# A change to a kernel

A Trainium2 kernel in raw Bass. Each change is traced through the code before it is run; then its result is given, and at the end why.

## The inputs

From the reference program:

~~~python
kernel_name = 'mk_conv_preact_d1_conv_nchw512_015b0d'
_drawn_inputs = setup_inputs
def setup_inputs(seed: int = 0):
    np.random.seed(seed)
    _w = jnp.asarray
    def _rec_inputs():
        import jax
        import jax.numpy as jnp
        _gk = jax.random.key(seed)
        x = -0.0001732 + 1 * jax.random.normal(jax.random.fold_in(_gk, 1), (4, 512, 48, 48), jnp.float32)
        return x
    x = _rec_inputs()
    def _L0_conv_setup():
        import jax, jax.numpy as jnp
        import numpy as np
        HEADS = 8
        key = jax.random.key(seed)
        ks = jax.random.split(key, 6)
        b, c, w, h = (4, 512, 48, 48)
        qc, vc = (512, 512)
        s = 1.0 / np.sqrt(c)
        return {'x': jax.random.normal(ks[0], (b, c, w, h), dtype=jnp.float32), 'Wq': jax.random.normal(ks[1], (qc, c), dtype=jnp.float32) * s, 'Wk': jax.random.normal(ks[2], (qc, c), dtype=jnp.float32) * s, 'Wv': jax.random.normal(ks[3], (vc, c), dtype=jnp.float32) * s, 'Wsc': jax.random.normal(ks[4], (vc, c), dtype=jnp.float32) * s, 'gamma': jax.random.normal(ks[5], (1, vc, 1, 1), dtype=jnp.float32)}
    _L0_conv_all = _L0_conv_setup()
    _L0_conv_in = {k: v for k, v in _L0_conv_all.items() if k in ('Wq', 'Wk', 'Wv', 'Wsc', 'gamma', )}
    del _L0_conv_all
    return {
        "x": x,
        "L0_conv_Wq": _L0_conv_in["Wq"],
        "L0_conv_Wk": _L0_conv_in["Wk"],
        "L0_conv_Wv": _L0_conv_in["Wv"],
        "L0_conv_Wsc": _L0_conv_in["Wsc"],
        "L0_conv_gamma": _L0_conv_in["gamma"],
    }
def setup_inputs(seed=0):
    import zlib
    import numpy as np
    out = dict(_drawn_inputs(seed))
    spreads = {}
    factors = {}
    for name, (base, spread) in spreads.items():
        noise = np.random.default_rng([zlib.crc32(name.encode()), seed]).standard_normal(out[name].shape)
        drawn = base * np.exp(spread * noise) if base else spread * noise
        out[name] = jnp.asarray(drawn.astype(out[name].dtype))
    for name, factor in factors.items():
        out[name] = (out[name] * factor).astype(out[name].dtype)
    return out
~~~

## The kernel

This version passes the check below. Parts that the changes do not touch are left out, as marked.

~~~python
from contextlib import ExitStack
import concourse.bass as bass
from concourse import mybir
F32 = mybir.dt.float32
F16 = mybir.dt.float16
BF16 = mybir.dt.bfloat16
ALU = mybir.AluOpType
ACT = mybir.ActivationFunctionType
AX = mybir.AxisListType
P = 128
BATCH, C, N = 4, 512, 48 * 48
HEADS = 8
D = C // HEADS
CT = C // P
BLOCKS = HEADS // 2
CH = 384
NCH = N // CH
QT = CH // P
MT = N // P
V1 = 2 * D + 1
OW = V1 + 1
PB = 3
PAIR = 2 * CH
# ... lines 24 to 27 left out
QS = 8.0
ONE = 256.0
SS = QS * QS
# ... lines 31 to 40 stand in the diff
    with ctx:
        def sb(name, shape, dt):
            return ctx.enter_context(nc.sbuf_tensor(name, shape, dt))
        def sem(name):
            return ctx.enter_context(nc.semaphore(name))
        QK = sb("QK", [P, 2, 2, 4, N], F16)
        QH, KH, QB, KB = (QK[:, :, :, i, :] for i in range(4))
        V = sb("V", [P, MT, HEADS * V1], F16)
        xh = sb("xh", [P, CT, N], F16)
        xl = sb("xl", [P, CT, N], F16)
        WT = sb("WT", [P, 4, 2, CT, C], F16)
        PE32 = sb("PE32", [P, PB, PAIR], F32)
        PLO = sb("PLO", [P, PB, PAIR], F16)
        xr = sb("xr", [P, N], F32)
        gx = sb("gx", [P, CT, CH], F32)
        attn = sb("attn", [P, N], F32)
        Oe = sb("Oe", [P, 2, QT, V1], F32)
        gam = sb("gam", [P, C], F32)
# ... lines 59 to 66 left out
        rc = sb("rc", [P, 2, QT, 1], F32)
        stat = sb("stat", [P, CT, NCH * 6], F32)
        mv = sb("mv", [P, CT, 2], F32)
        gn = sb("gn", [P, 11, CT], F32)
        gn_mean, gn_dev, gn_sq, gn_var, gn_ve, gn_root, gn_r, gn_a, gn_b, gn_rstd, gn_bias = (
            gn[:, i, :] for i in range(11))
        SL = [ctx.enter_context(nc.psum_tensor(f"SL{i}", [P, 2, 512], F32)) for i in range(2)]
        MX = ctx.enter_context(nc.psum_tensor("MX", [P, 2, 512], F32))
# ... lines 75 to 85 stand in the diff
        s_dfree = sem("s_dfree")
        s_score = sem("s_score")
        s_exp = sem("s_exp")
# ... lines 89 to 93 left out
        s_oe = sem("s_oe")
        s_rc = sem("s_rc")
        s_pool = sem("s_pool")
# ... lines 97 to 100 left out
        s_pack = [sem(f"s_pack{i}") for i in range(2)]
        s_qk = sem("s_qk")
        s_sh = sem("s_sh")
        s_g0 = [sem(f"s_g0{i}") for i in range(3)]
        s_gl = sem("s_gl")
        s_gx = sem("s_gx")
        s_gst = sem("s_gst")
        s_gt = sem("s_gt")
        s_gh = sem("s_gh")
        s_gno = sem("s_gno")
        s_rstd = sem("s_rstd")
# ... lines 112 to 115 left out
        s_gn0 = sem("s_gn0")
# ... lines 117 to 122 left out
        class At:
            def __init__(self):
                self.d = self.hi = self.blk = self.gs = self.gn = self.ring = self.qk = self.mxblk = 0
            def goto_body(self, b):
# ... lines 127 to 131 left out
                self.ring = self.ring + b * (BLOCKS + 4)
                self.qk = self.qk + b * BLOCKS
                self.mxblk = self.mxblk + b * BLOCKS
# ... lines 135 to 142 stand in the diff
            do.qk(at, 0, 1)
            do.opening(at)
            do.shift_parts(at)
            do.qk(at, 1, 0)
            do.shift(at, 0)
            do.qk(at, 1, 1)
            def body(b, at, last):
                for j in range(BLOCKS):
                    following = not last or j + 1 < BLOCKS
                    inside = "" if last else ("", "stats", "norm", "")[j]
                    do.attend(at, b, j, following, inside)
                    if following:
                        do.shift_parts(at)
                    if inside == "norm":
                        do.finish(at, b, j)
                        do.shortcut(at, b + 1)
                    if inside == "stats":
                        do.root(at)
                    if j == BLOCKS - 1 and not last:
                        do.values(at)
                    if not last or j + 2 < BLOCKS:
                        do.qk(at, (j + 2) % BLOCKS, 0)
                    if following:
                        do.shift(at, (j + 1) % 2)
                    if not last or j + 2 < BLOCKS:
                        do.qk(at, (j + 2) % BLOCKS, 1)
                    if inside != "norm":
                        do.finish(at, b, j)
            def placed(b):
                a = At()
                a.d, a.hi, a.blk, a.gs, a.gn = at.d, at.hi, at.blk, at.gs, at.gn
                a.ring, a.qk, a.mxblk = at.ring, at.qk, at.mxblk
                return a.goto_body(b)
# ... lines 176 to 181 stand in the diff
                chunks(lo, 0)
            else:
                with eng.Fori(lo, hi) as a:
                    chunks(a, lo)
        def attend_chunks(eng, chunk):
# ... lines 187 to 192 stand in the diff
            def qk_done(self, at, part):
                lo, hi = Q_PARTS[part]
                at.d += 2 * (hi - lo)
# ... lines 196 to 202 left out
            def inside(self, at, inside):
                if inside == "stats":
                    at.gs += 1
                if inside == "norm":
                    at.gn += 1
# ... lines 208 to 239 stand in the diff
                        sp.wait_ge(s_pack[u], PACK * (NCH // 2) * at.qk)
                    sp.sem_inc(s_spmark, 1)
                def stats(self, at, b):
# ... lines 243 to 245 left out
                def norm(self, at, b):
# ... lines 247 to 251 left out
                def piece(self, at, n):
                    if isinstance(at.ring, int) and at.ring + n // 3 == 0:
                        return
                    sp.wait_ge(s_st[n % 3], 16 * (at.ring + n // 3))
# ... lines 256 to 281 left out
                def qk(self, at, j, part):
                    par = j % 2
# ... lines 284 to 317 left out
                def finish(self, at, b, j):
                    for n in range(3):
                        sp.wait_ge(s_add, 3 * at.ring + n + 1)
# ... lines 321 to 325 left out
            for s in range(3):
                sp.wait_ge(s_st[s], 16 * BATCH * (CT + BLOCKS))
        @block.tensor
        def _(pe):
            def claim(at, exps=True):
                if exps and not (isinstance(at.blk, int) and at.blk == 0):
# ... lines 332 to 364 stand in the diff
                    pe.matmul(SL[0][:, 0, 0:CT], gmat[:, :], mv[:, :, 0], start=True, stop=True).then_inc(s_d, 1)
                    pe.wait_ge(s_gv, 3 * at.gs - 1)
                    pe.matmul(SL[1][:, 0, 0:CT], gmat[:, :], gn_var, start=True, stop=True).then_inc(s_d, 1)
# ... lines 368 to 386 stand in the diff
                    with pe.Fori(0, NCH) as c:
                        for n in range(2):
                            self.sum_shortcut(at, at.d + 2 * c + n, c, n)
                    at.ring += CT
                    at.d += U_SC
                def values(self, at):
                    pe.wait_ge(s_oe, NCH * at.blk)
                    claim(at)
                    with pe.Fori(0, MT // 2) as a:
                        for u in range(2):
                            self.sum_values(at, at.d + a * 2 + u, a * 2 + u, u)
                    at.d += U_V
                    at.hi += U_V
# ... lines 400 to 414 stand in the diff
                    def chunks(a, lo):
                        for u in range(2):
                            pe.wait_ge(s_dfree, at.d + (a - lo) * 2 + u - 1)
                            for w in range(2):
                                last = three(SL[u][:, w, 0:CH], [
# ... lines 420 to 422 left out
                            last.then_inc(s_d, 1)
                    if part == 0:
                        if isinstance(at.qk, int) and at.qk == 0:
                            pe.wait_ge(s_gl, NCH)
# ... lines 427 to 429 left out
                def top(self, par, n, c, k, wait=True):
                    i, h, t = k // (2 * PARTS), k // PARTS % 2, k % PARTS
                    if wait:
                        pe.wait_ge(s_mxf, n + k - 1)
                    pe.matmul(MX[:, k % 2, 0:CH], QH[:, par, h, bass.ds(c * CH + i * P, P)],
                              KH[:, par, h, t * CH:(t + 1) * CH], start=True, stop=True).then_inc(s_mx, 1)
                def shift_parts(self, at):
                    pass
                def shift(self, at, par):
                    pe.wait_ge(s_cc, 3 * at.mxblk)
                    pe.transpose(MX[0:4 * MT, 0, :].bitcast(F16)[:, 0:P], c16[:, :], identh[:, :]
# ... lines 441 to 448 stand in the diff
                        pe.wait_ge(s_rest, q * MT + kk + 1)
                        pe.wait_ge(s_restp, q * MT + kk + 1)
                        if kk == 0 and not first:
                            pe.wait_ge(s_oe, q)
                        for h in range(2):
                            v0 = (2 * j + h) * V1
                            for i in range(QT):
                                s0 = h * CH + i * P
                                acc = OB[:, h, i * OW:i * OW + V1]
                                upper = PE32[:, kk % PB, s0:s0 + P].bitcast(BF16)[:, 1:2 * P:2]
                                pe.matmul(acc, upper, V[:, kk, v0:v0 + V1], start=kk == 0 and i == 0,
                                          stop=False, skip_group_check=True)
                                last = pe.matmul(acc[:, D:V1], PLO[:, kk % PB, s0:s0 + P],
                                                 V[:, kk, v0 + D:v0 + V1], start=False,
                                                 stop=kk == MT - 1 and i == QT - 1, skip_group_check=True)
                        last.then_inc(s_pfree, 1)
# ... lines 465 to 477 stand in the diff
                                                 QB[0:D + 2, par, h, bass.ds(c * CH, CH)],
                                                 start=False, stop=True)
# ... lines 480 to 487 stand in the diff
                    self.inside(at, inside)
                    at.blk += 1
                    at.mxblk += 1 if following else 0
                def finish(self, at, b, j):
                    claim(at)
                    pe.wait_ge(s_post, at.blk * NCH + 1)
                    for n in range(U_FIN):
                        if n >= 2:
                            pe.wait_ge(s_dfree, at.d + n - 1)
                        for u in range(2):
                            for i in range(QT):
                                t = (n * 2 + u) * QT + i
                                last = pe.transpose(SL[n % 2][:, u, i * P:(i + 1) * P],
                                                    attn[:, t * P:(t + 1) * P], identf[:, :])
                        last.then_inc(s_d, 1)
                    at.ring += 1
                    at.d += U_FIN
            program(pe, Do())
# ... lines 506 to 537 stand in the diff
                    at.d += U_SC
                def take_values(self, d, m, u):
                    act.wait_ge(s_d, d + 1)
                    vv = V[:, bass.ds(m, 1), :].rearrange("p a (h x) -> p (a h) x", x=V1)
                    act.activation(vv[:, :, D:2 * D], OB[:, u, :].rearrange("p (h d) -> p h d", d=D),
                                   ACT.Copy, scale=QS / WS).then_inc(s_hi, 1)
# ... lines 544 to 554 left out
                def qk(self, at, j, part):
                    def chunks(a, lo):
                        for u in range(2):
                            act.wait_ge(s_d, at.d + (a - lo) * 2 + u + 1)
                            if not (isinstance(a, int) and isinstance(at.qk, int) and a + at.qk == 0):
# ... lines 560 to 567 stand in the diff
                    pairs(act, part, chunks)
                    self.qk_done(at, part)
# ... lines 570 to 573 left out
                def attend(self, at, b, j, following, inside):
                    def evacuate(q):
                        act.wait_ge(s_pfree, (q + 1) * MT)
                        act.wait_ge(s_post, q + 1)
                        act.activation(Oe[:, :, :, :],
                                       OB[:, :, 0:QT * OW].rearrange("p h (i x) -> p h i x", x=OW)[:, :, :, 0:V1],
                                       ACT.Copy).then_inc(s_oe, 1)
# ... lines 581 to 595 stand in the diff
                    at.blk += 1
                    at.mxblk += 1 if following else 0
                def finish(self, at, b, j):
                    at.ring += 1
                    at.d += U_FIN
            program(act, Do())
# ... lines 602 to 635 stand in the diff
                        steps[0] = steps[0] + 1
                        ins.then_inc(s_gn, 1)
                        dve.wait_ge(s_gn, steps[0])
                    dve.wait_ge(s_gst, NCH * at.gs)
# ... lines 640 to 643 left out
                    dve.wait_ge(s_d, at.d + 1)
# ... lines 645 to 647 left out
                    nc.vector.tensor_tensor(gn_var, gn_sq, mv[:, :, 1], ALU.add).then_inc(s_gv, 1)
                    dve.wait_ge(s_d, at.d + 2)
                    nc.vector.tensor_scalar(gn_ve, SL[1][:, 0, 0:CT], EPS, None, ALU.add).then_inc(s_gv, 1)
                    dve.wait_ge(s_gs, at.gs)
# ... lines 652 to 657 left out
                    nc.vector.tensor_scalar(gn_bias, gn_b, -1.0, None, ALU.mult).then_inc(s_rstd, 1)
                    dve.wait_ge(s_rstd, at.gs)
                    dve.sem_inc(s_dfree, 2)
# ... lines 661 to 679 stand in the diff
                    dve.wait_ge(s_d, d + 1)
                    piece = xrc[:, n % 3, :].rearrange("p (u n) -> p u n", u=2)
                    nc.vector.scalar_tensor_tensor(
                        out=piece, in0=SL[n % 2][:, :, 0:CH], scalar=1.0 / WS, in1=piece,
                        op0=ALU.mult, op1=ALU.add).then_inc(s_add, 1)
                    dve.wait_ge(s_add, 3 * ring + a * 6 + n + 1)
                    dve.sem_inc(s_dfree, 1)
                def rest_values(self, hi, m, u):
                    dve.wait_ge(s_hi, hi + 1)
# ... lines 689 to 717 left out
                def qk(self, at, j, part):
# ... lines 719 to 728 left out
                def top(self, n, c, k):
                    i, h, t = k // (2 * PARTS), k // PARTS % 2, k % PARTS
                    dve.wait_ge(s_mx, n + k + 1)
                    nc.vector.tensor_reduce(mx3[:, h, bass.ds(c * QT * PARTS + i * PARTS + t, 1)],
                                            MX[:, k % 2, 0:CH], AX.X, ALU.max).then_inc(s_mxf, 1)
                def shift_parts(self, at):
# ... lines 735 to 739 left out
                    nc.vector.tensor_scalar(c16[:, 0:2 * MT], cmx[:, :], -1.0 / ONE, None, ALU.mult).then_inc(s_cc, 1)
# ... lines 741 to 744 left out
                def shift(self, at, par):
                    dve.wait_ge(s_sh, at.mxblk)
                    if not (isinstance(at.mxblk, int) and at.mxblk == 1):
                        dve.wait_ge(s_crow, 64 * (at.mxblk - 1))
                    nc.vector.tensor_copy(cT[:, :], MX[0:4 * MT, 0, :].bitcast(F16)[:, 0:P]).then_inc(s_ct, 1)
                def attend(self, at, b, j, following, inside):
                    def split(q, k):
                        dve.wait_ge(s_exp, q * MT + k + 1)
                        nc.vector.tensor_tensor(
                            PLO[:, k % PB, 0:SHARE], PE32[:, k % PB, 0:SHARE],
                            PE32[:, k % PB, 0:SHARE].bitcast(BF16)[:, 1:2 * SHARE:2],
                            ALU.subtract).then_inc(s_rest, 1)
# ... lines 757 to 773 stand in the diff
                    attend_chunks(dve, chunk)
                    split(at.blk * NCH + NCH - 1, MT - 1)
# ... lines 776 to 779 left out
                def finish(self, at, b, j):
                    for n in range(U_FIN):
                        dve.wait_ge(s_ld[n], 16 * (at.ring + 1))
                        dve.wait_ge(s_d, at.d + n + 1)
                        piece = xrc[:, n, :].rearrange("p (u n) -> p u n", u=2)
                        nc.vector.tensor_tensor(piece, SL[n % 2][:, :, 0:CH], piece, ALU.add).then_inc(s_add, 1)
# ... lines 786 to 788 left out
                    at.d += U_FIN
            program(dve, Do())
# ... lines 791 to 797 stand in the diff
                    nc.gpsimd.memset(Oe[:, :, :, :], 0.0).then_inc(s_gno, 1)
                    nc.gpsimd.memset(gmat[:, :], 1.0 / GROUP).then_inc(s_pool, 1)
                    pool.wait_ge(s_pool, 3)
                    for m in (identf, identh):
                        nc.gpsimd.affine_select(out=m[:, :], in_=m[:, :], compare_op=ALU.not_equal, fill=1.0,
                                                base=0, pattern=[[-1, P]], channel_multiplier=1
                                                ).then_inc(s_const, 1)
                    g = gmat[:, :].rearrange("p (g i) -> p g i", i=GROUP)
                    nc.gpsimd.affine_select(out=g, in_=g, compare_op=ALU.is_ge, fill=0.0, base=0,
                                            pattern=[[-GROUP, P // GROUP], [0, GROUP]], channel_multiplier=1
                                            ).then_inc(s_pool, 1)
                    pool.wait_ge(s_pool, 4)
# ... lines 810 to 829 stand in the diff
                    at.d += U_SC
                def values(self, at):
                    at.d += U_V
                    at.hi += U_V
                def qk(self, at, j, part):
                    self.qk_done(at, part)
                def shift_parts(self, at):
                    pass
                def shift(self, at, par):
# ... lines 839 to 854 stand in the diff
                            attn[:, bass.ds(c * CH, CH)].rearrange("p (i h d) -> p h i d", h=2, d=D),
                            sums, g.to_broadcast([P, 2, QT, D]), ALU.mult).then_inc(s_post, 1)
                    def chunk(c, first):
                        q = at.blk * NCH + c
                        for k in range(MT):
                            pool.wait_ge(s_exp, q * MT + k + 1)
                            nc.gpsimd.tensor_tensor(
# ... lines 862 to 881 stand in the diff
    from concourse.bass_utils import run_bass_kernel_spmd
    nc = bacc.Bacc("TRN2", target_bir_lowering=False, num_devices=1, dynamic_dma_scratch_size=1024)
# ... lines 884 to 896 left out
~~~

## The check

Each version is built for the chip and then run in the instruction-level simulator with its race detector on. The run must end, and the outputs must be finite and agree with the reference within bounds. A version can fail by a data race, a semaphore race, a deadlock, NaN or inf, wrong values, a read of memory that it has not written, or a refusal by the build. The simulator fills memory that was never written with NaN and refuses most reads of bytes that still belong to an earlier tile.

## Change 1, to the kernel above

~~~diff
--- before.py
+++ after.py
@@ -31,10 +31,13 @@
 UNITS = NCH * MT
 TOPS = 2 * UNITS
 PACK = 6 * 16
-SHARE = 384
+SHARE = 320
 G4 = CT * CH
 U_W, U_GN, U_SC, U_V, U_QK, U_FIN = 4 * CT, 2, CT * 3, MT, NCH, 3
-OPEN_TOPS = (range(0, 7), range(7, 14), range(14, 21), range(21, 29), range(29, 36))
+OPEN_TOPS = (range(0, 6), range(6, 12), range(12, 18), range(18, 27), range(27, 36))
+LATE = 5
+NORM_UNITS = (5, 8, 11, 14)
+WEIGH_UNITS = (2, 4, 6)
 Q_PARTS = ((0, 1), (1, NCH // 2))
 def build(nc, x, wq, wk, wv, wsc, gamma, out):
     ctx = ExitStack()
@@ -75,11 +78,12 @@
         OB = ctx.enter_context(nc.psum_tensor("OB", [P, 2, 512], F32))
         stage = gx[:, :, :].rearrange("p t n -> p (t n)").bitcast(F16).rearrange(
             "p (s a n) -> p s a n", s=2, a=4)
-        gx3 = (gx[:, :, :], *(t[:, 0:G4].rearrange("p (t n) -> p t n", t=CT) for t in (xr, attn)))
+        gx3 = [t[:, 0:G4].rearrange("p (t n) -> p t n", t=CT) for t in (
+            PE32[:, :, :].rearrange("p a n -> p (a n)"), xr, attn)]
         wnat = [t[:, :, :].rearrange("p t n -> p (t n)").bitcast(F32) for t in (xh, xl)]
         xrc = xr[:, :].rearrange("p (s n) -> p s n", s=3)
         s_const = sem("s_const")
-        s_wld = sem("s_wld")
+        s_wld = [sem(f"s_wld{i}") for i in range(2)]
         s_gam = sem("s_gam")
         s_d = sem("s_d")
         s_hi = sem("s_hi")
@@ -135,8 +139,9 @@
                 return self
         def program(eng, do):
             at = At()
-            do.open_stats(at)
-            do.weights(at)
+            for half in range(2):
+                do.open_stats(at, half)
+                do.weights(at, half)
             do.root(at)
             do.open_norm(at)
             do.qk(at, 0, 0)
@@ -176,6 +181,9 @@
             with eng.Fori(0, BATCH - 1) as b:
                 body(b, placed(b), False)
             body(BATCH - 1, placed(BATCH - 1), True)
+        def open_pieces(half):
+            return range(half * 3, half * 3 + 3)
+        OPEN_NORM = (3, 4, 5, 0, 1, 2)
         def pairs(eng, part, chunks):
             lo, hi = Q_PARTS[part]
             if hi - lo == 1:
@@ -187,6 +195,12 @@
             chunk(0, True)
             with eng.Fori(1, NCH) as c:
                 chunk(c, False)
+        def tops_at(k, h, first):
+            s = 2 * k + h
+            if not first:
+                return range(s, s + 1)
+            ends = [max(0, e - 2 * LATE) * 2 * MT // (2 * MT - 2 * LATE) for e in (s, s + 1)]
+            return range(*ends)
         def exps_before(at):
             return at.blk * UNITS
         class Phases:
@@ -208,32 +222,31 @@
         @block.sync
         def _(sp):
             class Do(Phases):
-                def weights(self, at):
-                    for i, w in enumerate((wq, wk, wv, wsc)):
-                        dst = wnat[i // 2][:, (i % 2) * CT * C:(i % 2 + 1) * CT * C]
+                def weights(self, at, half):
+                    for i, w in enumerate(((wq, wk), (wv, wsc))[half]):
+                        dst = wnat[half][:, i * CT * C:(i + 1) * CT * C]
                         sp.dma_start(dst.rearrange("p (t c) -> p t c", t=CT),
-                                     w.rearrange("(t p) c -> p t c", p=P)).then_inc(s_wld, 16)
-                    sp.dma_start(gam[:, :], gamma.partition_broadcast(P)).then_inc(s_gam, 16)
+                                     w.rearrange("(t p) c -> p t c", p=P)).then_inc(s_wld[half], 16)
+                    if half == 1:
+                        sp.dma_start(gam[:, :], gamma.partition_broadcast(P)).then_inc(s_gam, 16)
                 def pieces(self, b, done, before):
                     rows = x[bass.ds(b * C, C), :].rearrange("(t p) n -> p t n", p=P)
                     with sp.Fori(0, NCH) as c:
                         sp.wait_ge(done, before + c)
                         sp.dma_start(gx[:, :, :], rows[:, :, bass.ds(c * CH, CH)]).then_inc(s_gx, 16)
-                def open_stats(self, at):
+                def open_piece(self, c):
                     rows = x[0:C, :].rearrange("(t p) n -> p t n", p=P)
-                    for c in range(NCH):
+                    sp.dma_start(gx3[c % 3], rows[:, :, c * CH:(c + 1) * CH]).then_inc(s_g0[c % 3], 16)
+                def open_stats(self, at, half):
+                    for c in open_pieces(half):
                         if c >= 3:
                             sp.wait_ge(s_gst, c - 2)
-                        sp.dma_start(gx3[c % 3], rows[:, :, c * CH:(c + 1) * CH]).then_inc(s_g0[c % 3], 16)
-                    at.gs += 1
+                        self.open_piece(c)
+                    at.gs += half
                 def open_norm(self, at):
-                    rows = x[0:C, :].rearrange("(t p) n -> p t n", p=P)
-                    for c in range(NCH):
-                        if c < 3:
-                            sp.wait_ge(s_gst, NCH - 2 + c)
-                        else:
-                            sp.wait_ge(s_gl, c - 2)
-                        sp.dma_start(gx3[c % 3], rows[:, :, c * CH:(c + 1) * CH]).then_inc(s_g0[c % 3], 16)
+                    for c in OPEN_NORM[3:]:
+                        sp.wait_ge(s_gl, c + 1)
+                        self.open_piece(c)
                     at.gn += 1
                 def stage_packed(self, at):
                     for u in range(2):
@@ -332,33 +345,33 @@
                     pe.wait_ge(s_exp, exps_before(at))
                 pe.wait_ge(s_dfree, at.d)
                 pe.sem_inc(s_phase, 1)
-            def three(dst, terms):
+            def three(dst, terms, beside=lambda: None):
                 n = 0
                 for lhs, rhs in terms:
+                    beside()
                     last = pe.matmul(dst, lhs, rhs, start=n == 0, stop=n == len(terms) - 1)
                     n += 1
                 return last
             PARTS3 = [(0, 0), (0, 1), (1, 0)]
             xp = (xh, xl)
             class Do(Phases):
-                def weights(self, at):
-                    pe.wait_ge(s_const, 5)
-                    pe.wait_ge(s_wld, 64)
-                    for w in range(4):
-                        wn = wnat[w // 2][:, (w % 2) * CT * C:(w % 2 + 1) * CT * C].rearrange(
-                            "p (t c) -> p t c", t=CT)
+                def weights(self, at, half):
+                    pe.wait_ge(s_const, 3)
+                    pe.wait_ge(s_wld[half], 32)
+                    for w in range(2):
+                        wn = wnat[half][:, w * CT * C:(w + 1) * CT * C].rearrange("p (t c) -> p t c", t=CT)
                         for t in range(CT):
-                            n = w * CT + t
+                            n = (2 * half + w) * CT + t
                             if n >= 2:
                                 pe.wait_ge(s_dfree, n - 1)
                             for o in range(CT):
                                 last = pe.transpose(SL[n % 2][:, 0, o * P:(o + 1) * P],
                                                     wn[:, o, t * P:(t + 1) * P], identf[:, :])
                             last.then_inc(s_d, 1)
-                    at.d += U_W
-                    at.hi += U_W
-                def open_stats(self, at):
-                    at.gs += 1
+                    at.d += U_W // 2
+                    at.hi += U_W // 2
+                def open_stats(self, at, half):
+                    at.gs += half
                 def root(self, at):
                     claim(at)
                     pe.wait_ge(s_gv, 3 * at.gs - 2)
@@ -368,19 +381,19 @@
                     at.d += U_GN
                 def open_norm(self, at):
                     at.gn += 1
-                def sum_shortcut(self, at, d, c, n):
+                def sum_shortcut(self, at, d, c, n, beside=lambda: None):
                     pe.wait_ge(s_dfree, d - 1)
                     for u in range(2):
                         o0 = (2 * n + u) * P
                         last = three(SL[n][:, u, 0:CH], [
                             (WT[:, 3, wp, t, o0:o0 + P], xp[p][:, t, bass.ds(c * CH, CH)])
-                            for t in range(CT) for wp, p in PARTS3])
+                            for t in range(CT) for wp, p in PARTS3], beside)
                     last.then_inc(s_d, 1)
-                def sum_values(self, at, d, m, u):
+                def sum_values(self, at, d, m, u, beside=lambda: None):
                     pe.wait_ge(s_dfree, d - 1)
                     three(OB[:, u, :], [
                         (xp[p][:, t, bass.ds(m * P, P)], WT[:, 2, wp, t, :])
-                        for t in range(CT) for wp, p in PARTS3]).then_inc(s_d, 1)
+                        for t in range(CT) for wp, p in PARTS3], beside).then_inc(s_d, 1)
                 def shortcut(self, at, b):
                     pe.wait_ge(s_gno, NCH * (at.gn - 1) + 1)
                     claim(at)
@@ -400,15 +413,23 @@
                 def opening(self, at):
                     for u in range(2):
                         pe.wait_ge(s_pack[u], PACK * (NCH // 2) * at.qk)
+                    pe.wait_ge(s_const, 6)
                     claim(at)
                     def chunk(c, first):
                         for n in range(5):
-                            for k in OPEN_TOPS[n]:
-                                self.top(0, c * 2 * MT, c, k, not (first and k < 2))
+                            todo = list(OPEN_TOPS[n])
+                            steps = 3 * CT * (1 if n < 3 else 2)
+                            every = steps // len(todo)
+                            count = [0]
+                            def beside():
+                                if count[0] % every == 0 and todo:
+                                    k = todo.pop(0)
+                                    self.top(0, c * 2 * MT, c, k, not (first and k < 2))
+                                count[0] = count[0] + 1
                             if n < 3:
-                                self.sum_values(at, at.d + c * 5 + n, c * 3 + n, n % 2)
+                                self.sum_values(at, at.d + c * 5 + n, c * 3 + n, n % 2, beside)
                             else:
-                                self.sum_shortcut(at, at.d + c * 5 + n, c, n - 3)
+                                self.sum_shortcut(at, at.d + c * 5 + n, c, n - 3, beside)
                     attend_chunks(pe, chunk)
                     self.opened(at)
                 def qk(self, at, j, part):
@@ -441,8 +462,6 @@
                                  ).then_inc(s_sh, 1)
                 def attend(self, at, b, j, following, inside):
                     par = j % 2
-                    for u in range(2):
-                        pe.wait_ge(s_pack[u], PACK * (NCH // 2) * at.qk)
                     pe.wait_ge(s_crow, 64 * at.mxblk)
                     claim(at, exps=False)
                     def weigh(q, kk, first=False):
@@ -465,13 +484,16 @@
                     def chunk(c, first):
                         q = at.blk * NCH + c
                         for k in range(MT):
-                            if following:
-                                self.top(1 - par, (at.mxblk * NCH + c) * 2 * MT, c, 2 * k)
+                            if k == 1 and not first:
+                                weigh(q - 1, MT - 1)
+                            if k == LATE and first and following:
+                                for u in range(2):
+                                    pe.wait_ge(s_pack[u], PACK * (NCH // 2) * at.qk)
                             if not (first and k < 2):
                                 pe.wait_ge(s_exp, q * MT + k - 1)
                             for h in range(2):
-                                if following and h:
-                                    self.top(1 - par, (at.mxblk * NCH + c) * 2 * MT, c, 2 * k + 1)
+                                for n in tops_at(k, h, first) if following else ():
+                                    self.top(1 - par, (at.mxblk * NCH + c) * 2 * MT, c, n)
                                 pe.matmul(SL[k % 2][:, h, 0:CH], KH[:, par, h, k * P:(k + 1) * P],
                                           QH[:, par, h, bass.ds(c * CH, CH)], start=True, stop=False)
                                 last = pe.matmul(SL[k % 2][:, h, 0:CH], KB[0:D + 2, par, h, k * P:(k + 1) * P],
@@ -480,8 +502,8 @@
                             last.then_inc(s_score, 1)
                             if k >= 2:
                                 weigh(q, k - 2, first)
-                            elif not first:
-                                weigh(q - 1, MT + k - 2)
+                            elif k == 0 and not first:
+                                weigh(q - 1, MT - 2)
                     attend_chunks(pe, chunk)
                     for kk in (MT - 2, MT - 1):
                         weigh(at.blk * NCH + NCH - 1, kk)
@@ -506,32 +528,32 @@
         @block.scalar
         def _(act):
             class Do(Phases):
-                def weights(self, at):
-                    for n in range(U_W):
+                def weights(self, at, half):
+                    for n in range(half * U_W // 2, (half + 1) * U_W // 2):
                         act.wait_ge(s_d, n + 1)
                         act.activation(WT[:, n // CT, 0, n % CT, :], SL[n % 2][:, 0, :], ACT.Copy,
                                        scale=WS).then_inc(s_hi, 1)
-                    at.d += U_W
-                    at.hi += U_W
-                def open_stats(self, at):
-                    at.gs += 1
+                    at.d += U_W // 2
+                    at.hi += U_W // 2
+                def open_stats(self, at, half):
+                    at.gs += half
                 def root(self, at):
                     act.wait_ge(s_gv, 3 * at.gs)
                     act.activation(gn_root, gn_ve, ACT.Sqrt).then_inc(s_gs, 1)
                     at.d += U_GN
-                def norm_piece(self, g, c):
-                    act.wait_ge(s_rstd, g + 1)
-                    act.wait_ge(s_gx, 16 * (NCH * (2 * g - 1) + c + 1))
-                    for t in range(CT):
-                        last = act.activation(gx[:, t, :], gx[:, t, :], ACT.Identity,
-                                              bias=gn_bias[:, t:t + 1], scale=gn_rstd[:, t:t + 1])
-                    last.then_inc(s_gt, 1)
-                    act.wait_ge(s_gt, NCH * g + c + 1)
-                    act.activation(xh[:, :, bass.ds(c * CH, CH)], gx[:, :, :], ACT.Copy).then_inc(s_gh, 1)
+                def norm_scale(self, g, c, t):
+                    if t == 0:
+                        act.wait_ge(s_rstd, g + 1)
+                        act.wait_ge(s_gx, 16 * (NCH * (2 * g - 1) + c + 1))
+                    act.activation(gx[:, t, :], gx[:, t, :], ACT.Identity, bias=gn_bias[:, t:t + 1],
+                                   scale=gn_rstd[:, t:t + 1]).then_inc(s_gt, 1)
+                def norm_upper(self, g, c, t):
+                    act.wait_ge(s_gt, CT * (NCH * g + c) + t + 1)
+                    act.activation(xh[:, t, bass.ds(c * CH, CH)], gx[:, t, :], ACT.Copy).then_inc(s_gh, 1)
                 def open_norm(self, at):
-                    for c in range(NCH):
-                        act.wait_ge(s_gt, c + 1)
-                        act.activation(xh[:, :, c * CH:(c + 1) * CH], gx3[c % 3], ACT.Copy).then_inc(s_gh, 1)
+                    for n, c in enumerate(OPEN_NORM):
+                        act.wait_ge(s_gt, CT * (n + 1))
+                        act.activation(xh[:, :, c * CH:(c + 1) * CH], gx3[c % 3], ACT.Copy).then_inc(s_gh, CT)
                     at.gn += 1
                 def shortcut(self, at, b):
                     at.ring += CT
@@ -560,8 +582,6 @@
                                 act.wait_ge(s_pack[u], PACK * (NCH // 2 * at.qk + a))
                             act.activation(stage[:, u, 1:3, :], SL[u][:, :, 0:CH],
                                            ACT.Copy, scale=QS / WS).then_inc(s_hi, 1)
-                    if part == 0 and isinstance(at.qk, int) and at.qk == 0:
-                        act.wait_ge(s_gl, NCH)
                     if part == 0 and not isinstance(at.qk, int):
                         act.wait_ge(s_gno, NCH * (at.gn - 1) + 1)
                         act.wait_ge(s_gst, NCH * at.gs)
@@ -581,15 +601,17 @@
                     def chunk(c, first):
                         q = at.blk * NCH + c
                         for k in range(MT):
-                            if k == 2 and not first:
+                            if k == 1 and not first:
                                 evacuate(q - 1)
                             act.wait_ge(s_score, q * MT + k + 1)
                             if not (first and k < PB):
                                 act.wait_ge(s_pfree, q * MT + k - PB + 1)
                             act.activation(PE32[:, k % PB, :].rearrange("p (h n) -> p h n", h=2),
                                            SL[k % 2][:, :, 0:CH], ACT.Exp, scale=1.0 / SS).then_inc(s_exp, 1)
-                            if k == 6 and inside == "norm":
-                                self.norm_piece(at.gn, c)
+                            if k in NORM_UNITS and inside == "norm":
+                                self.norm_scale(at.gn, c, NORM_UNITS.index(k))
+                            if k - 1 in NORM_UNITS and inside == "norm":
+                                self.norm_upper(at.gn, c, NORM_UNITS.index(k - 1))
                     attend_chunks(act, chunk)
                     evacuate(at.blk * NCH + NCH - 1)
                     self.inside(at, inside)
@@ -602,34 +624,32 @@
         @block.vector
         def _(dve):
             class Do(Phases):
-                def weights(self, at):
-                    nc.vector.memset(QK[D:D + 2, :, :, 3, :], ONE).then_inc(s_const, 1)
-                    nc.vector.memset(V[:, :, :].rearrange("p a (h x) -> p (a h) x", x=V1)[:, :, 2 * D:V1],
-                                     1.0).then_inc(s_const, 1)
-                    for n in range(U_W):
+                def weights(self, at, half):
+                    for n in range(half * U_W // 2, (half + 1) * U_W // 2):
                         dve.wait_ge(s_hi, n + 1)
                         nc.vector.scalar_tensor_tensor(
                             out=WT[:, n // CT, 1, n % CT, :], in0=SL[n % 2][:, 0, :], scalar=WS,
                             in1=WT[:, n // CT, 0, n % CT, :], op0=ALU.mult, op1=ALU.subtract
                             ).then_inc(s_dfree, 1)
-                    dve.wait_ge(s_gam, 16)
-                    nc.vector.tensor_scalar(gam[:, :], gam[:, :], 1.0 / QS, None, ALU.mult).then_inc(s_const, 1)
-                    at.d += U_W
-                    at.hi += U_W
-                def stats_piece(self, g, c):
-                    dve.wait_ge(s_gx, 16 * (2 * NCH * (g - 1) + c + 1))
-                    for t in range(CT):
-                        last = nc.vector.bn_stats(stat[:, t, bass.ds(c * 6, 6)], gx[:, t, :])
-                    last.then_inc(s_gst, 1)
-                def open_stats(self, at):
-                    nc.vector.memset(gn[:, :, :], 0.0).then_inc(s_gn0, 1)
-                    for c in range(NCH):
+                    at.d += U_W // 2
+                    at.hi += U_W // 2
+                def stats_piece(self, g, c, t):
+                    if t == 0:
+                        dve.wait_ge(s_gx, 16 * (2 * NCH * (g - 1) + c + 1))
+                    one = nc.vector.bn_stats(stat[:, t, bass.ds(c * 6, 6)], gx[:, t, :])
+                    if t == CT - 1:
+                        one.then_inc(s_gst, 1)
+                def open_stats(self, at, half):
+                    if half == 0:
+                        nc.vector.memset(gn[:, :, :], 0.0).then_inc(s_gn0, 1)
+                    for c in open_pieces(half):
                         dve.wait_ge(s_g0[c % 3], 16 * (c // 3 + 1))
                         for t in range(CT):
                             last = nc.vector.bn_stats(stat[:, t, c * 6:c * 6 + 6], gx3[c % 3][:, t, :])
                         last.then_inc(s_gst, 1)
-                    dve.wait_ge(s_gn0, 1)
-                    at.gs += 1
+                    if half == 1:
+                        dve.wait_ge(s_gn0, 1)
+                    at.gs += half
                 def root(self, at):
                     steps = [(at.gs - 1) * 9]
                     def link(ins):
@@ -661,19 +681,24 @@
                     at.d += U_GN
                 def open_norm(self, at):
                     def scale(c):
-                        dve.wait_ge(s_g0[c % 3], 16 * (2 + c // 3 + 1))
+                        dve.wait_ge(s_g0[c % 3], 32 if c >= 3 else 48)
                         for t in range(CT):
                             last = nc.vector.tensor_scalar(
                                 gx3[c % 3][:, t, :], gx3[c % 3][:, t, :], gn_mean[:, t:t + 1],
                                 gn_rstd[:, t:t + 1], ALU.subtract, ALU.mult)
-                        last.then_inc(s_gt, 1)
-                    scale(0)
-                    for c in range(NCH):
-                        if c + 1 < NCH:
-                            scale(c + 1)
-                        dve.wait_ge(s_gh, c + 1)
+                        last.then_inc(s_gt, CT)
+                    def lower(n):
+                        c = OPEN_NORM[n]
+                        dve.wait_ge(s_gh, CT * (n + 1))
                         nc.vector.tensor_tensor(xl[:, :, c * CH:(c + 1) * CH], gx3[c % 3],
                                                 xh[:, :, c * CH:(c + 1) * CH], ALU.subtract).then_inc(s_gl, 1)
+                    scale(OPEN_NORM[0])
+                    for n in range(1, NCH):
+                        scale(OPEN_NORM[n])
+                        lower(n - 1)
+                    lower(NCH - 1)
+                    dve.wait_ge(s_gam, 16)
+                    nc.vector.tensor_scalar(gam[:, :], gam[:, :], 1.0 / QS, None, ALU.mult).then_inc(s_const, 1)
                     at.gn += 1
                 def add_shortcut(self, d, ring, a, n):
                     dve.wait_ge(s_ld[n % 3], 16 * (ring + a * 2 + n // 3 + 1))
@@ -757,17 +782,17 @@
                     def chunk(c, first):
                         q = at.blk * NCH + c
                         for k in range(MT):
-                            if following:
-                                self.top((at.mxblk * NCH + c) * 2 * MT, c, 2 * k)
-                                self.top((at.mxblk * NCH + c) * 2 * MT, c, 2 * k + 1)
-                            if k:
-                                split(q, k - 1)
-                            elif not first:
-                                split(q - 1, MT - 1)
-                            if k == 4 and not first:
+                            for h in range(2):
+                                for n in tops_at(k, h, first) if following else ():
+                                    self.top((at.mxblk * NCH + c) * 2 * MT, c, n)
+                                if h == 0 and k:
+                                    split(q, k - 1)
+                                elif h == 0 and not first:
+                                    split(q - 1, MT - 1)
+                            if k == 2 and not first:
                                 invert(q - 1)
-                            if k == 9 and inside == "stats":
-                                self.stats_piece(at.gs, c)
+                            if k in NORM_UNITS and inside == "stats":
+                                self.stats_piece(at.gs, c, NORM_UNITS.index(k))
                     def invert(q):
                         dve.wait_ge(s_oe, q + 1)
                         nc.vector.reciprocal(rc[:, :, :, :], Oe[:, :, :, 2 * D:V1]).then_inc(s_rc, 1)
@@ -791,7 +816,7 @@
         @block.gpsimd
         def _(pool):
             class Do(Phases):
-                def weights(self, at):
+                def constants(self):
                     nc.gpsimd.memset(identf[:, :], 0.0).then_inc(s_pool, 1)
                     nc.gpsimd.memset(identh[:, :], 0.0).then_inc(s_pool, 1)
                     nc.gpsimd.memset(rc[:, :, :, :], 0.0).then_inc(s_post, 1)
@@ -810,20 +835,27 @@
                     nc.gpsimd.affine_select(out=g, in_=g, compare_op=ALU.is_ge, fill=0.0, base=GROUP - 1,
                                             pattern=[[GROUP, P // GROUP], [0, GROUP]], channel_multiplier=-1
                                             ).then_inc(s_const, 1)
-                    at.d += U_W
-                    at.hi += U_W
-                def open_stats(self, at):
-                    at.gs += 1
+                    nc.gpsimd.memset(V[:, :, :].rearrange("p a (h x) -> p (a h) x", x=V1)[:, :, 2 * D:V1],
+                                     1.0).then_inc(s_const, 1)
+                    nc.gpsimd.memset(QK[D:D + 2, :, :, 3, :], ONE).then_inc(s_const, 1)
+                def weights(self, at, half):
+                    at.d += U_W // 2
+                    at.hi += U_W // 2
+                def open_stats(self, at, half):
+                    at.gs += half
                 def root(self, at):
                     at.d += U_GN
-                def norm_piece(self, g, c):
-                    pool.wait_ge(s_gh, NCH * g + c + 1)
+                def norm_lower(self, g, c, t):
+                    pool.wait_ge(s_gh, CT * (NCH * g + c) + t + 1)
                     pool.sem_inc(s_mark, 1)
-                    nc.gpsimd.tensor_tensor(xl[:, :, bass.ds(c * CH, CH)], gx[:, :, :],
-                                            xh[:, :, bass.ds(c * CH, CH)], ALU.subtract).then_inc(s_gno, 1)
+                    one = nc.gpsimd.tensor_tensor(xl[:, t, bass.ds(c * CH, CH)], gx[:, t, :],
+                                                  xh[:, t, bass.ds(c * CH, CH)], ALU.subtract)
+                    if t == CT - 1:
+                        one.then_inc(s_gno, 1)
                 def open_norm(self, at):
                     at.gn += 1
                 def opening(self, at):
+                    pool.wait_ge(s_const, 6)
                     self.opened(at)
                 def shortcut(self, at, b):
                     at.ring += CT
@@ -839,16 +871,20 @@
                     pass
                 def attend(self, at, b, j, following, inside):
                     pool.wait_ge(s_d, at.d)
-                    def weigh_by(q, c):
-                        step = 4 + 2 * q
+                    def weigh_by(q, c, step):
+                        n = 4 + 2 * q
                         sums = Oe[:, :, :, 0:D]
-                        pool.wait_ge(s_oe, q + 1)
-                        nc.gpsimd.tensor_tensor(sums, sums, Oe[:, :, :, D:2 * D], ALU.add).then_inc(s_pool, 1)
-                        pool.wait_ge(s_rc, q + 1)
-                        pool.wait_ge(s_pool, step + 1)
-                        nc.gpsimd.tensor_tensor(sums, sums, rc[:, :, :, :].to_broadcast([P, 2, QT, D]),
-                                                ALU.mult).then_inc(s_pool, 1)
-                        pool.wait_ge(s_pool, step + 2)
+                        if step == 0:
+                            pool.wait_ge(s_oe, q + 1)
+                            nc.gpsimd.tensor_tensor(sums, sums, Oe[:, :, :, D:2 * D], ALU.add).then_inc(s_pool, 1)
+                            return
+                        if step == 1:
+                            pool.wait_ge(s_rc, q + 1)
+                            pool.wait_ge(s_pool, n + 1)
+                            nc.gpsimd.tensor_tensor(sums, sums, rc[:, :, :, :].to_broadcast([P, 2, QT, D]),
+                                                    ALU.mult).then_inc(s_pool, 1)
+                            return
+                        pool.wait_ge(s_pool, n + 2)
                         pool.sem_inc(s_mark, 1)
                         g = gam[:, j * P:(j + 1) * P].rearrange("p (h o d) -> p h o d", h=2, o=1)
                         nc.gpsimd.tensor_tensor(
@@ -862,20 +898,22 @@
                                 PLO[:, k % PB, SHARE:], PE32[:, k % PB, SHARE:],
                                 PE32[:, k % PB, SHARE:].bitcast(BF16)[:, 1:2 * (PAIR - SHARE):2],
                                 ALU.subtract).then_inc(s_restp, 1)
-                            if k == 8 and not first:
-                                weigh_by(q - 1, c - 1)
-                            if k == 14 and inside == "norm":
-                                self.norm_piece(at.gn, c)
+                            if k in WEIGH_UNITS and not first:
+                                weigh_by(q - 1, c - 1, WEIGH_UNITS.index(k))
+                            if k - 3 in NORM_UNITS and inside == "norm":
+                                self.norm_lower(at.gn, c, NORM_UNITS.index(k - 3))
                     attend_chunks(pool, chunk)
-                    weigh_by(at.blk * NCH + NCH - 1, NCH - 1)
+                    for step in range(3):
+                        weigh_by(at.blk * NCH + NCH - 1, NCH - 1, step)
                     self.inside(at, inside)
                     at.blk += 1
                     at.mxblk += 1 if following else 0
                 def finish(self, at, b, j):
                     at.ring += 1
                     at.d += U_FIN
-            pool.wait_ge(s_gam, 16)
-            program(pool, Do())
+            do = Do()
+            do.constants()
+            program(pool, do)
 def kernel(x, L0_conv_Wq, L0_conv_Wk, L0_conv_Wv, L0_conv_Wsc, L0_conv_gamma):
     import numpy as np
     import concourse.bacc as bacc
~~~

### Trace

1. The hunks in order.
- Constants: `SHARE` 384 to 320, a new `OPEN_TOPS`, and `LATE`, `NORM_UNITS`, `WEIGH_UNITS`.
- `gx3[0]` moves from `gx` to `PE32`; `s_wld` becomes two semaphores.
- `program` runs `open_stats` and `weights` in two halves; `OPEN_NORM` and `tops_at` are new.
- SP: halved weight loads; `open_norm` reloads only pieces 0 to 2 behind `s_gl`.
- PE: `s_const` waits of 3 and 6; tops placed between the matmuls of `opening`; the `s_pack` wait moved to `k == LATE`; one `weigh` moved.
- ACT: per-`t` norm steps on `s_gt` and `s_gh`; the `s_gl` wait in `qk` removed; `evacuate` at k = 1.
- DVE: memsets leave; `open_norm` reordered; `gam` scaling moved; `invert` at k = 2.
- Pool: `constants`, per-`t` `norm_lower`, `weigh_by` in three steps, the `s_gam` wait removed.

2. `s_const`. The increments, all on Pool, are identf (1), identh (2), gmat (3), the V ones (4) and the KB rows (5). The sixth is DVE's `gam` scaling at the end of `open_norm`. PE now runs `pe.wait_ge(s_const, 3)` before it reads `identf`, and it later reads `gmat` in `root`. Can other increments meet 3? The Trainium skill, "TensorE: Matmul & The Clock Gate", states that GPSIMD queues are FIFO per Q7 core, and "GPSIMD Engine Reference" that an instruction completes only when all eight cores are done, so the five Pool increments arrive in order. The DVE increment follows `root`, which needs PE matmuls issued after the wait. The first three increments are therefore the right ones. The value 6 needs all six, which covers V, KB and `gam` for PE and Pool, and it replaces the removed `s_gam` wait.

3. Opening loads. Half 0 loads pieces 0, 1, 2 into `PE32`, `xr`, `attn`. Half 1 waits for `s_gst` 1, 2, 3 before pieces 3, 4, 5, which are the DVE reads of the same slots. `PE32` holds 3 × 768 = 2304 fp32 per partition against `G4` = 1536, so the view fits. PE waits for `s_wld[half]` at 32, the full count of two DMAs. `s_d`, `s_hi` and `s_dfree` keep the global index n from 0 to 15.

4. `open_norm`, order 3, 4, 5, 0, 1, 2. Pieces 3 to 5 are resident with `s_g0` at 32; reloads bring 48. DVE issues scale(3), scale(4), lower(0), scale(5), lower(1), scale(0), lower(2), and so on. scale(0) needs the reload of slot 0, which SP issues at `s_gl` ≥ 1, given by lower(0), the last reader of piece 3. Reloads 1 and 2 need `s_gl` 2 and 3, given by lower(1) and lower(2), each issued before the scale that depends on it. No cycle forms. ACT waits for `s_gt` at 4(n+1), and DVE for `s_gh` at 4(n+1); both end at 24. `xh` and `xl` alias `wnat`. All transposes finish before `s_dfree` reaches 16, which PE's `root` claims, and the norm steps follow `root`.

5. The removed `act.wait_ge(s_gl, NCH)`. It protected `stage`, which aliases `gx`, while `gx` held opening pieces. `gx` is no longer an opening slot, and ACT's write still follows `s_d` from a PE that waited for `s_gl` ≥ 6. The first Exp into `PE32` follows PE scores issued after that same wait, so lower on slot 0 is finished by then.

6. Tops in `opening`. For n = 0 to 2 there are 12 terms and 6 tops, with every = 2, so pops occur at counts 0, 2, …, 10, six in all. For n = 3, 4 there are 24 calls and 9 tops, again every = 2, so pops occur at 0 to 16, nine in all. All 36 tops are issued in order. They write `MX` banks with `start=True`. The Trainium skill, "PSUM — Partial Sum Buffer", states that such a matmul clears written-bits only in its own bank, so the open groups in `OB` and `SL` are untouched. DVE's `opening` is left out; it appears in no hunk, so it follows the shared `OPEN_TOPS` if it uses it. With that grouping, the tops of group n wait only on DVE tops of group n or of earlier groups, and DVE reaches them after work on earlier groups.

7. `tops_at` for the first chunk uses floor(max(0, e − 10) × 36 / 26). s = 10 gives 0..1, s = 11 gives 1..2, s = 12 gives 2..4, and s = 35 gives 34..36. The ranges are contiguous over 0 to 35 and hold at most two tops. The first top comes at k = 5, h = 0, after the `s_pack` wait. Can PE and DVE block each other? DVE's `split(q, k-1)` follows the tops of (k, 0) and needs the Exp of k − 1, whose score PE already issued. PE's `weigh(q, k-2)` needs a split that DVE issued in unit k − 1. PE's top n waits for reduction n − 2, which DVE issues earlier. The chain is acyclic.

8. The moved `s_pack` wait. The scores of the current `par` read packs two `qk` calls old. The previous block waited for those at k = 5, or `opening` did, since both of the first two `qk` calls precede block 0 and `opening` waits after `qk(0)`. For block 0, `par` 0 is covered by `opening`. The last block is covered by the wait in the block before it. `pe.wait_ge(s_cc, 3 * at.mxblk)` and the `s_crow` wait still guard the `MX` transpose.

9. Chunk boundary. PE issues score 0, weigh(q−1, 16), weigh(q−1, 17), score 1, score 2, and then weigh(q, 0) behind `s_oe` ≥ q. ACT issues Exp 0, then `evacuate(q-1)`, which needs `s_pfree` ≥ 18q, given by weigh 17. That weigh needs only the splits of unit 17, of which DVE issues its part after top 0 at k = 0. `evacuate` also needs `s_post` ≥ q, from step 2 of `weigh_by(q-2)` at k = 6 of the previous chunk. `invert` overwrites `rc` behind `s_oe`, which follows that `s_post`, which follows step 1 through `s_pool` at n + 2. `s_pool` still gains two per chunk from a base of 4.

10. Inside norm, with g = 1. The base 4(6 + c) + t + 1 starts at 25, after the opening's 24. ACT scales at k = 5, 8, 11, 14 and copies at 6, 9, 12, 15, alternating on distinct `gx[:, t, :]`. Pool subtracts at k = 8, 11, 14, 17. Only t = 3 increments `s_gno`; earlier subtractions complete before it by the per-core order of step 2. SP's `norm` waits are left out. The next chunk's t = 0 waits for `s_gx`, whose load follows the piece's completion count, which keeps its units. Stats increment `s_gst` once per chunk from the last `bn_stats` on DVE.

11. `SHARE` = 320. DVE covers 0:320 with a bf16 view 1:640:2, which has 320 elements. Pool covers 448 columns with view 1:896:2, which has 448 elements. PE waits for both halves. The new Pool memsets target SBUF; the KB memset starts at partition 64 with two partitions, a quadrant start.

12. Weighing. No certain fault appears. The riskiest new access is the reload into `PE32`, `xr` and `attn` while their resident pieces are still being normalised, closed by `sp.wait_ge(s_gl, c + 1)`. Next is the partial wait `s_const` ≥ 3, closed by the Pool order and by the dependence of DVE's increment on PE. Residual risk lies in that partial wait and in the omitted SP and DVE lines. The forecast is a pass.

Verdict before the run: it passes the check (chance of passing: 66 in 100).

### Result

The version failed with a data race.

~~~text
RaceCondition: Serialization hazard (Pool instruction with Q7 core 4 writing SBUF partitions 64-79 then Pool instruction with Q7 core 0 writing SBUF partitions 64-79): the earlier instruction is Pool instruction #15 and engine Pool is only synchronized with Pool instructions through #13 when the current instruction issues; two Q7 cores both reading, or both writing, the same 16 SBUF partitions at the same time can corrupt data and hang the Pool engine (seen on trn2 hardware). Make the Pool engine wait for the earlier instruction's completion before it issues the current one.
Earlier instruction:
I-21607 :  PL Memset out=[dt.float16@V_set+128:[[18576, 128], [129, 144]]] mode=Const constant=15360  update:S[s_const]++1
Current instruction:
I-21608 :  PL Memset out=[dt.float16@QK_set+2366208:[[36864, 2], [9216, 4], [1, 2304]]] mode=Const constant=23552  update:S[s_const]++1
~~~

## Trying a fix

The message names #15, the `V` memset, still unfinished when the `QK` memset issues; Pool is synchronized only through #13. `V` starts at partition 0, so core 4 writes partitions 64-79. The change moved the `QK` memset to Pool, and `D` = 64 makes core 0 serve its two rows there. No wait stands between them. The repair must wait for `V` before `QK`. A Pool wait for `s_const` 4 alone would be miscounted: DVE's `gam` increment follows `root`, hence PE's wait for 3, but follows neither `V` nor the new wait. DVE must therefore wait for 5 before it scales `gam`. This keeps the total of 6 and both Pool memsets; `s_pool` would shift the base in `weigh_by`. No other printed Pool instruction starts off partition 0.

~~~diff
--- before.py
+++ after.py
@@ -698,4 +698,5 @@
                         lower(n - 1)
                     lower(NCH - 1)
+                    dve.wait_ge(s_const, 5)
                     dve.wait_ge(s_gam, 16)
                     nc.vector.tensor_scalar(gam[:, :], gam[:, :], 1.0 / QS, None, ALU.mult).then_inc(s_const, 1)
@@ -838,4 +839,5 @@
                     nc.gpsimd.memset(V[:, :, :].rearrange("p a (h x) -> p (a h) x", x=V1)[:, :, 2 * D:V1],
                                      1.0).then_inc(s_const, 1)
+                    pool.wait_ge(s_const, 4)
                     nc.gpsimd.memset(QK[D:D + 2, :, :, 3, :], ONE).then_inc(s_const, 1)
                 def weights(self, at, half):
~~~

The wait for 4 counts three selects and `V`, so no earlier Pool write is open at the `QK` memset. Its increment gives 5, and only then can DVE add the sixth, so no count is mistaken. Pool's constants wait on nothing from DVE, hence no new deadlock, and no storage is added. The main risk is a second fault in the large schedule change, which stopped this early; a pass is somewhat likelier than not. Chance of passing: 69 in 100.

The patched version passed the check.

The run confirms that the two memsets needed order, and the patch cures that hazard; the patched version was not run on a chip. "Still unfinished" says more than the message does: it shows only that nothing makes Pool wait for the `V` memset before the `QK` memset issues. It gives up the overlap of the memsets. Neither wait was tested alone. "DVE must therefore wait for 5" is too strong: a DVE wait for 4 already orders the `gam` increment after the four that Pool counts. The `QK` memset could instead sit on VectorE beside the `gam` scaling.

## Why change 1 failed

The deciding rule comes from the message: two Q7 cores must not both read, or both write, the same 16 partitions unsynchronised, even where the bytes are disjoint. In the passing kernel both memsets ran on VectorE, with no Q7 cores involved. On trn2 such a meeting has been seen to corrupt data and hang the Pool engine; whether it occurs depends on timing, and the failing version was not run on a chip.

The trace in hindsight. Step 11 reached the line and dismissed it: "the KB memset starts at partition 64 with two partitions, a quadrant start." That tests whether the operand is legal, not which core serves it.

Step 2 took "FIFO per Q7 core" from the Trainium skill, but passed over the warning of its page "GPSIMD Engine Reference" that consecutive Pool instructions are not a barrier between cores. Per-core order protects a pair only if the same core serves the same partitions in both, and this was never asked for the memsets.

Step 12 therefore ranked the wrong risks. Its partial wait, `s_const` ≥ 3, did not have to change: the patched version passes with it.

To carry over. When an instruction moves to GpSimd, compare its start partition and partition range with those of the Pool instructions before and after it. If the ranges overlap but start at different partitions, look for a wait on the earlier instruction's completion, even where the bytes are disjoint. Before adding that wait on a shared semaphore, check that no other engine's increment can stand in for the one it is meant to count.
